# Equivariant graph layer: node projections, gathered edge messages, segment sums, gated update

A Trainium2 kernel in raw Bass, and a series of changes to it. Each change is traced through the code, then its result is given.

The first stage walks 12,500 node rows in 24 steps of four 128-row blocks plus a rest of two: SP loads `xq`, the vector engine forms mean and variance, the scalar engine normalizes with ReLU, and the tensor engine transposes and multiplies by `w_nodes` into two tables. The second stage repeats a block for `passes` windows; each block covers 65 quads of four 768-edge slots and a tail, with Pool gathering table rows, the tensor and scalar engines running the radial network, and the vector engine building `msg`. A one-hot matmul sums the messages in `ps_agg`, and the vector engine adds the sums into two neighbouring column blocks of `agg`. The last stage turns sums into means, applies the second linear map and a tanh gate, and writes `out`. Within a block the engines run separate programs, ordered against each other by counted semaphores, with many buffers rotating over two or four slots.

## The inputs

The reference program's inputs, by name, type and shape:

~~~text
x: float32 [12500, 128]
src: int32 [200000]
dst: int32 [200000]
edge_attr_4: float32 [200000, 4]
edge_weight: float32 [200000]
node_vec1: float32 [12500, 1]
L0_gnn_sc_ws: float32 [32, 32]
L0_gnn_sc_wv: float32 [32, 32]
L0_gnn_lin1_ws: float32 [32, 32]
L0_gnn_lin1_wv: float32 [32, 32]
L0_gnn_fc_w1: float32 [8, 64]
L0_gnn_fc_w2: float32 [64, 64]
L0_gnn_fc_w3: float32 [64, 128]
L0_gnn_lin2_ws: float32 [64, 32]
L0_gnn_lin2_wv: float32 [64, 32]
L0_gnn_alpha_w: float32 [64, 1]
~~~

## The kernel

This version passes the check below. Parts that the changes do not touch are left out, as marked.

~~~python
from contextlib import ExitStack
import numpy as np
import concourse.bass as bass
from concourse import mybir
F32 = mybir.dt.float32
I32 = mybir.dt.int32
ALU = mybir.AluOpType
ACT = mybir.ActivationFunctionType
AX_X = mybir.AxisListType.X
P = 128
NODES, DIM = 12500, 128
EDGES = 200000
MUL, RBF, HID = 32, 8, 64
CUTOFF = 6.0
EPS = 1e-5
TILES = 6
GROUP = TILES * P
SLOTS = 4
QUAD = SLOTS * GROUP
ITERS = EDGES // QUAD
assert EDGES - ITERS * QUAD <= GROUP
HALF = QUAD // 2
SEGS = 16
SEG = QUAD // SEGS
UNIT = 2 * SEG
UNITS = HALF // UNIT
EDGES_PAD = (ITERS + 2) * QUAD
DCOLS = EDGES_PAD // P
GROUPS = (ITERS + 1) * SLOTS
OFFSET = [(u % 2) * HALF + (u // 2) * GROUP for u in range(SLOTS)]
NO_NODE = 1 << 20
NBLK = -(-NODES // P)
NB = 4
STEPS = NBLK // NB
REST = NBLK - STEPS * NB
REST_ROWS = [min(P, NODES - (STEPS * NB + j) * P) for j in range(REST)]
MSG = 8 * MUL
COLS = MSG + 1
TINY = 2e-5
FAR = 65536.0
ROUND = 1.5 * 2 ** 23
TURN = float(np.nextafter(np.float32(2 * np.pi), np.float32(0)))
def at_least(eng, sem, value):
    if not isinstance(value, int) or value > 0:
        eng.wait_ge(sem, value)
def gnn_kernel(nc, x, src, dst, sh, dist, node_vec, sc_ws, sc_wv, lin1_ws, lin1_wv,
               fc_w1, fc_w2, fc_w3, lin2_ws, lin2_wv, alpha_w, out):
    lin_table = nc.dram_tensor("lin_table", [NODES, DIM], F32, kind="Internal").ap()
    sc_table = nc.dram_tensor("sc_table", [NODES, DIM], F32, kind="Internal").ap()
    a_table = nc.dram_tensor("a_table", [EDGES_PAD], F32, kind="Internal").ap()
    q_table = nc.dram_tensor("q_table", [EDGES_PAD], F32, kind="Internal").ap()
    key_table = nc.dram_tensor("key_table", [GROUPS * GROUP], F32, kind="Internal").ap()
    def node_rows(table, step):
        return table[bass.ds(step * (NB * P), NB * P), :].rearrange("(b p) d -> p b d", p=P)
    def rest_rows(table, j):
        lo = (STEPS * NB + j) * P
        return table[lo:lo + REST_ROWS[j], :]
    def group_blocks():
        return [(b, min(P, GROUPS - b * P)) for b in range(-(-GROUPS // P))]
    GB = len(group_blocks())
    with ExitStack() as top:
        def sb(name, shape, dt=F32, ctx=top):
            return ctx.enter_context(nc.sbuf_tensor(name, shape, dt))
# ... lines 64 to 72 left out
        w_alpha = sb("w_alpha", [2 * MUL, 1])
        attr_lin = sb("attr_lin", [P, NBLK])
        attr_lin2 = sb("attr_lin2", [P, NBLK])
        dst_f = sb("dst_f", [P, GB, GROUP])
        row1 = sb("row1", [P, GB, GROUP])
        win_lo = sb("win_lo", [P, GB])
        win_hi = sb("win_hi", [P, GB])
        at_lo = sb("at_lo", [P, GROUPS])
        at_hi = sb("at_hi", [P, GROUPS])
        blk_f = sb("blk_f", [1, GROUPS])
        blk_i = sb("blk_i", [1, GROUPS], I32)
        passes_i = sb("passes_i", [1, 1], I32)
        with ExitStack() as st:
            def s1(name, shape, dt=F32):
                return sb(name, shape, dt, st)
            def sem(name):
                return st.enter_context(nc.semaphore(name))
            XB = 4
# ... lines 91 to 109 left out
            ones = s1("ones", [P, P])
            attr_raw = s1("attr_raw", [NBLK, P])
            dst_i = s1("dst_i", [P, GB, GROUP], I32)
            least = s1("least", [P, GB])
# ... lines 114 to 128 left out
            psT = st.enter_context(nc.psum_tensor("psT", [P, 2, NB * P], F32))
            psN = st.enter_context(nc.psum_tensor("psN", [P, 2, NB, 2 * DIM], F32))
            psW = st.enter_context(nc.psum_tensor("psW", [P, 512], F32))
            psA = st.enter_context(nc.psum_tensor("psA", [P, 512], F32))
            x_in = [sem(f"x_in{b}") for b in range(XB)]
            stored = [sem(f"stored{b}") for b in range(XB)]
            dist_in, dst_in, attr_in = sem("dist_in"), sem("dst_in"), sem("attr_in")
            w_nodes_in, w_edges_in, tables_out = sem("w_nodes_in"), sem("w_edges_in"), sem("tables_out")
            zeroed, shaped, iotas, ones_set = sem("zeroed"), sem("shaped"), sem("iotas"), sem("ones_set")
            bn_done, aggr_done, var_ready, std_ready = sem("bn_done"), sem("aggr_done"), sem("var_ready"), sem("std_ready")
            rstd_ready, norm_ready, h_ready = sem("rstd_ready"), sem("norm_ready"), sem("h_ready")
            transposed, hT_ready, nodes_done, evacuated = sem("transposed"), sem("hT_ready"), sem("nodes_done"), sem("evacuated")
# ... lines 141 to 144 left out
            UNROLL = XB
            LOOPS = (STEPS - UNROLL) // UNROLL
            PEELED = LOOPS * UNROLL
            with nc.Block() as block:
                @block.sync
                def _(sp):
                    def load_x(t, j):
                        t, b = t + j // XB, j % XB
                        sp.dma_start(xq[:, b], node_rows(x, t * XB + b)).then_inc(x_in[b], 16)
                    def load_rest():
                        b = STEPS % XB
                        for r in range(REST):
                            sp.dma_start(xq[0:REST_ROWS[r], b, r], rest_rows(x, r)).then_inc(x_in[b], 16)
                    def store(t, b):
                        sp.wait_ge(evacuated, t * XB + b + 1)
                        sp.dma_start(node_rows(lin_table, t * XB + b), node_out[:, b, :, 0:DIM]).then_inc(stored[b], 16)
                        sp.dma_start(node_rows(sc_table, t * XB + b), node_out[:, b, :, DIM:]).then_inc(stored[b], 16)
                    for j in range(XB):
                        load_x(0, j)
                    sp.wait_ge(zeroed, 1)
                    sp.dma_start(attr_raw[0:NBLK - 1, :], node_vec[0:(NBLK - 1) * P, :].rearrange("(b p) o -> b (p o)", p=P)).then_inc(attr_in, 16)
                    sp.dma_start(attr_raw[NBLK - 1:NBLK, 0:NODES - (NBLK - 1) * P],
                                 node_vec[(NBLK - 1) * P:, :].rearrange("(b p) o -> b (p o)", b=1)).then_inc(attr_in, 16)
                    for b, n in group_blocks():
                        sp.dma_start(dst_i[0:n, b, :], dst[b * P * GROUP:(b * P + n) * GROUP].rearrange("(g e) -> g e", e=GROUP)).then_inc(dst_in, 16)
                    sp.dma_start(d_in[:], dist.rearrange("(p c) -> p c", p=P)).then_inc(dist_in, 16)
                    with sp.Fori(0, LOOPS) as t:
                        for j in range(UNROLL):
                            sp.wait_ge(h_ready, t * UNROLL + j + 1)
                            load_x(t, j + XB)
                            store(t, j)
# ... lines 176 to 194 left out
                def _(pool):
                    pool.memset(attr_raw[:], 0.0).then_inc(zeroed, 1)
                    pool.memset(w_nodes[:], 0.0).then_inc(zeroed, 1)
                    pool.memset(ident[:], 0.0).then_inc(zeroed, 1)
# ... lines 199 to 233 left out
                def _(act):
                    act.wait_ge(zeroed, 2)
                    for c, (ws, wv) in enumerate(((lin1_ws, lin1_wv), (sc_ws, sc_wv))):
                        act.dma_start(w_nodes[0:MUL, c * DIM:c * DIM + MUL], ws).then_inc(w_nodes_in, 16)
                        for m in range(3):
                            lo = c * DIM + (m + 1) * MUL
                            act.dma_start(w_nodes[MUL + m:DIM:3, lo:lo + MUL], wv).then_inc(w_nodes_in, 16)
                    def sqrt(t, j):
                        n, b = t * UNROLL + j, j % 2
                        act.wait_ge(var_ready, n + 1)
                        act.activation(std[:, b, :], var_eps[:, b, :], ACT.Sqrt).then_inc(std_ready, 1)
                    def normalize(t, j, blocks=NB):
                        n, b = t * UNROLL + j, j % 2
                        act.wait_ge(norm_ready, n + 1)
                        at_least(act, transposed, n - 1)
                        for k in range(blocks):
                            last = act.activation(h[:, b, k, :], xq[:, j % XB, k, :], ACT.Relu,
                                                  bias=shift[:, b, k:k + 1], scale=rstd[:, b, k:k + 1])
                        last.then_inc(h_ready, 1)
                    def evacuate(t, j, blocks=NB):
                        n, b = t * UNROLL + j, j % XB
                        act.wait_ge(nodes_done, n + 1)
                        at_least(act, stored[b], 32 * (t + j // XB))
                        for k in range(blocks):
                            blk = n * NB + k
                            last = act.activation(node_out[:, b, k, :], psN[:, j % 2, k, :], ACT.Copy,
                                                  scale=attr_lin[:, bass.ds(blk, 1)])
                        last.then_inc(evacuated, 1)
                    def step(t, j):
                        n = t * UNROLL + j
                        ahead = not isinstance(n, int)
                        if ahead or n + 1 <= STEPS:
                            normalize(t, j + 1, NB if ahead or n + 1 < STEPS else REST)
                        if ahead or n + 2 <= STEPS:
                            sqrt(t, j + 2)
                        evacuate(t, j, NB if ahead or n < STEPS else REST)
                    sqrt(0, 0)
                    sqrt(0, 1)
                    normalize(0, 0)
                    act.wait_ge(attr_ready, 2)
                    with act.Fori(0, LOOPS) as t:
                        for j in range(UNROLL):
                            step(t, j)
                    for n in range(PEELED, STEPS + 1):
                        step(n // UNROLL, n % UNROLL)
                    act.wait_ge(dist_in, 16)
                    act.activation(d_abs[:], d_in[:], ACT.Abs).then_inc(abs_ready, 1)
                    act.wait_ge(dist_step, 4)
                    act.activation(turns[:], turns[:], ACT.Sin, scale=-TURN).then_inc(cos_ready, 1)
                @block.tensor
                def _(pe):
                    def turn(t, j, blocks=NB):
                        n, b = t * UNROLL + j, j % 2
                        pe.wait_ge(h_ready, n + 1)
                        at_least(pe, hT_ready, n - 1)
                        for k in range(blocks):
                            last = pe.transpose(psT[:, b, k * P:(k + 1) * P], h[:, b, k, :], ident[:])
                        last.then_inc(transposed, 1)
                    def product(t, j, blocks=NB):
                        n, b = t * UNROLL + j, j % 2
                        pe.wait_ge(hT_ready, n + 1)
                        at_least(pe, evacuated, n - 1)
                        for k in range(blocks):
                            last = pe.matmul(psN[:, b, k, :], hT[:, b, k * P:(k + 1) * P], w_nodes[:], start=True, stop=True)
                        last.then_inc(nodes_done, 1)
                    pe.wait_ge(shaped, 1)
                    pe.wait_ge(attr_in, 32)
                    pe.transpose(psA[:, 0:NBLK], attr_raw[:], ident[0:NBLK, 0:NBLK]).then_inc(attr_turned, 1)
                    turn(0, 0)
                    pe.wait_ge(w_nodes_in, 16 * 8)
                    for j in range(UNROLL):
                        product(0, j)
                        turn(0, j + 1)
                    with pe.Fori(1, LOOPS) as t:
                        for j in range(UNROLL):
                            product(t, j)
                            turn(t, j + 1)
                    for n in range(PEELED, STEPS + 1):
                        product(n // UNROLL, n % UNROLL, NB if n < STEPS else REST)
                        if n < STEPS:
                            turn(n // UNROLL, n % UNROLL + 1, NB if n + 1 < STEPS else REST)
                    pe.wait_ge(ones_set, 1)
                    pe.wait_ge(diag_ready, GB)
                    for b, n in group_blocks():
                        last = pe.matmul(psW[:, b * P:b * P + n], ones[0:n, :], base_diag[0:n, b, 0:n], start=True, stop=True)
                    last.then_inc(spread, 1)
                    pe.wait_ge(win_step, 8 * GB + 1)
                    pe.wait_ge(attr_ready, 2)
                    pe.matmul(psA[0:1, 0:P], widest[:], ident[:], start=True, stop=True).then_inc(span_row, 1)
                @block.vector
                def _(dve):
# ... lines 325 to 337 left out
                    dve.wait_ge(attr_turned, 1)
                    dve.tensor_scalar(attr_lin[:], psA[:, 0:NBLK], float(MUL ** -0.5), None, ALU.mult).then_inc(attr_ready, 1)
                    dve.tensor_scalar(attr_lin2[:], psA[:, 0:NBLK], float((2 * MUL) ** -0.5), None, ALU.mult).then_inc(attr_ready, 1)
                    def stats(t, j, blocks=NB):
                        n, b = t * UNROLL + j, j % 2
                        landed = 16 * (t + j // XB + 1)
                        dve.wait_ge(x_in[j % XB], landed if blocks == NB else landed - 16 + 16 * REST)
                        for k in range(NB):
                            dve.bn_stats(bn[:, b, k, :], xq[:, j % XB, k, :]).then_inc(bn_done, 1)
                        dve.wait_ge(bn_done, n * NB + NB)
                        dve.nop(nofuse=True)
                        for k in range(NB):
                            dve.bn_aggr(mean_var[:, b, k, :], bn[:, b, k, :]).then_inc(aggr_done, 1)
                        dve.wait_ge(aggr_done, n * NB + NB)
                        dve.tensor_scalar(var_eps[:, b, :], mean_var[:, b, :, 1], EPS, None, ALU.add).then_inc(var_ready, 1)
                    def scales(t, j):
                        n, b = t * UNROLL + j, j % 2
                        dve.wait_ge(std_ready, n + 1)
                        at_least(dve, h_ready, n - 1)
                        dve.reciprocal(rstd[:, b, :], std[:, b, :]).then_inc(rstd_ready, 1)
                        dve.wait_ge(rstd_ready, n + 1)
                        dve.scalar_tensor_tensor(out=shift[:, b, :], in0=mean_var[:, b, :, 0], scalar=-1.0, in1=rstd[:, b, :],
                                                 op0=ALU.mult, op1=ALU.mult).then_inc(norm_ready, 1)
                    def copy_hT(t, j, blocks=NB):
                        n, b = t * UNROLL + j, j % 2
                        dve.wait_ge(transposed, n + 1)
                        at_least(dve, nodes_done, n - 1)
                        dve.tensor_copy(hT[:, b, 0:blocks * P], psT[:, b, 0:blocks * P]).then_inc(hT_ready, 1)
                    def step(t, j):
                        n = t * UNROLL + j
                        ahead = not isinstance(n, int)
                        copy_hT(t, j, NB if ahead or n < STEPS else REST)
                        if ahead or n + 2 <= STEPS:
                            stats(t, j + 2, NB if ahead or n + 2 < STEPS else REST)
                            scales(t, j + 2)
                    stats(0, 0)
                    stats(0, 1)
                    scales(0, 0)
                    scales(0, 1)
                    for j in range(UNROLL):
                        step(0, j)
                    with dve.Fori(1, LOOPS) as t:
                        for j in range(UNROLL):
                            step(t, j)
                    for n in range(PEELED, STEPS + 1):
                        step(n // UNROLL, n % UNROLL)
                    win = 0
                    dve.wait_ge(dst_in, 16 * GB)
                    dve.wait_ge(ones_set, 4)
                    for b, n in group_blocks():
                        dve.tensor_copy(dst_f[0:n, b, :], dst_i[0:n, b, :]).then_inc(win_step, 1)
# ... lines 389 to 412 left out
                    dve.wait_ge(win_step, win + 6)
                    dve.tensor_scalar(at_lo[:], off_f[:], part_f[:, 0:1], None, ALU.is_le).then_inc(win_step, 1)
                    dve.tensor_scalar(at_hi[:], off_f[:], part_f[:, 0:1], None, ALU.is_gt).then_inc(win_step, 1)
                    dve.tensor_scalar(blk_f[:], blk0_i[:], -1.0, None, ALU.add).then_inc(win_step, 1)
                    dve.wait_ge(span_row, 1)
# ... lines 418 to 445 left out
                    dve.tensor_scalar(w3[:], w3[:], float(HID ** -0.5), None, ALU.mult).then_inc(const_step, 1)
        passes = nc.values_load(passes_i[0:1, 0:1], min_val=1, max_val=NBLK)
        with ExitStack() as st:
            def s2(name, shape, dt=F32):
                return sb(name, shape, dt, st)
            sems = []
            def sem(name):
                sems.append(st.enter_context(nc.semaphore(name)))
                return sems[-1]
# ... lines 455 to 469 left out
            dot = s2("dot", [P, TILES, MUL])
            w_sh0 = s2("w_sh0", [P, TILES, 2, MUL])
            w_s = s2("w_s", [P, TILES, MUL])
            msg = s2("msg", [P, TILES, COLS])
            ps_rbf = st.enter_context(nc.psum_tensor("ps_rbf", [P, 2, 256], F32))
            ps_h1 = st.enter_context(nc.psum_tensor("ps_h1", [P, 2, 512], F32))
            ps_h2 = st.enter_context(nc.psum_tensor("ps_h2", [P, 2, 512], F32))
            ps_w = st.enter_context(nc.psum_tensor("ps_w", [P, 8 * P], F32))
            ps_agg = st.enter_context(nc.psum_tensor("ps_agg", [P, 512], F32))
            key_step, key_out, ones_col = sem("key_step"), sem("key_out"), sem("ones_col")
            src_in = [sem(f"src_in{u}") for u in range(SLOTS)]
            key_in = [sem(f"key_in{u}") for u in range(SLOTS)]
            harm_in = [sem(f"harm_in{u}") for u in range(SLOTS)]
            gathered = [sem(f"gathered{u}") for u in range(SLOTS)]
            aq_in, blk_ready = sem("aq_in"), sem("blk_ready")
            rbf_spread, k_ready, frac_ready, sine_ready, rbf_ready = (
                sem("rbf_spread"), sem("k_ready"), sem("frac_ready"), sem("sine_ready"), sem("rbf_ready"))
            h1_done, h1_ready, h2_done, h2_ready = sem("h1_done"), sem("h1_ready"), sem("h2_done"), sem("h2_ready")
            w_ready, w_read, lin_read, msg_ready, sums_ready = (
                sem("w_ready"), sem("w_read"), sem("lin_read"), sem("msg_ready"), sem("sums_ready"))
            onehot_ready, lin_sh_ready, dot2_ready, dot_ready = (
                sem("onehot_ready"), sem("lin_sh_ready"), sem("dot2_ready"), sem("dot_ready"))
            w_sh0_ready, w_s_ready, o11_ready, o00_ready = (
                sem("w_sh0_ready"), sem("w_s_ready"), sem("o11_ready"), sem("o00_ready"))
            lo_added, hi_added = sem("lo_added"), sem("hi_added")
            def w_part(i):
                return ps_w[:, 0:TILES * P].rearrange("p (t w c) -> p t w c", t=TILES, c=MUL)[:, :, i, :]
            def sh_part(u, m):
                return harm[:, u, :, m].unsqueeze(2).to_broadcast([P, TILES, MUL])
            def sh_vec(u):
                return harm[:, u, :, 1:4].unsqueeze(3).to_broadcast([P, TILES, 3, MUL])
            def lin_s(u):
                return lin_g[:, u, :, 0:MUL]
            def lin_v(u):
                return lin_g[:, u, :, MUL:].rearrange("p t (m c) -> p t m c", m=3)
            msg_o00, msg_o11 = msg[:, :, 0:MUL], msg[:, :, MUL:2 * MUL]
            msg_vec = msg[:, :, 2 * MUL:MSG].rearrange("p t (m o c) -> p t m o c", m=3, o=2)
            msg_o01, msg_o10 = msg_vec[:, :, :, 0, :], msg_vec[:, :, :, 1, :]
            def spread_m(ap):
                return ap.unsqueeze(2).to_broadcast([P, TILES, 3, MUL])
            with nc.Fori(0, passes):
                with nc.Block() as block:
                    @block.sync
                    def _(sp):
                        def edges(i, u):
                            return bass.ds(i * QUAD + OFFSET[u], GROUP)
                        def load_src(i, u):
                            sp.dma_start(src_ix[:, u, :], src[edges(i, u)].rearrange("(p j) -> p j", j=TILES)).then_inc(src_in[u], 16)
                        def load_harm(i, u):
                            sp.dma_start(harm[:, u], sh[edges(i, u), :].rearrange("(p j) m -> p j m", j=TILES)).then_inc(harm_in[u], 16)
                        def load_key(i, u):
                            sp.dma_start(key[:, u, :], key_table[edges(i, u)].rearrange("(p j) -> p j", j=TILES)).then_inc(key_in[u], 16)
                        def load_aq(i):
                            for k, table in enumerate((a_table, q_table)):
                                sp.dma_start(aq[:, k, :], table[bass.ds(i * QUAD, QUAD)].rearrange("(s c) -> s c", s=SEGS)).then_inc(aq_in, 16)
                        for u in range(SLOTS):
# ... lines 526 to 529 left out
                        for b, n in group_blocks():
                            sp.wait_ge(key_step, 3 + 2 * (b + 1))
                            sp.dma_start(key_table[b * P * GROUP:(b * P + n) * GROUP].rearrange("(g e) -> g e", e=GROUP),
                                         key_all[0:n, b, :]).then_inc(key_out, 16)
                        sp.wait_ge(key_out, 16 * GB)
                        for u in range(SLOTS):
                            load_key(0, u)
                        sp.wait_ge(rbf_spread, 1)
                        load_aq(1)
                        with sp.Fori(0, ITERS) as i:
                            for u in range(SLOTS):
                                sp.wait_ge(gathered[u], 16 * TILES * (i + 1))
# ... lines 542 to 550 left out
                            sp.wait_ge(src_in[u], 16 * (ITERS + 1))
                            sp.wait_ge(key_in[u], 16 * (ITERS + 1))
                            sp.wait_ge(harm_in[u], 16 * (ITERS + 1))
                    @block.gpsimd
                    def _(pool):
                        def gather(i, u, first=False):
                            pool.wait_ge(src_in[u], 16 * (i + 1))
                            if not first:
                                pool.wait_ge(lin_read, i * SLOTS + u - SLOTS + 1)
                            pool.nop(nofuse=True)
                            for j in range(TILES):
                                pool.indirect_dma_start(
                                    lin_g[:, u, j, :], None, lin_table,
                                    bass.IndirectOffsetOnAxis(ap=src_ix[:, u, j:j + 1], axis=0)).then_inc(gathered[u], 16)
                        for u in range(SLOTS):
                            gather(0, u, first=True)
                        with pool.Fori(1, ITERS) as i:
                            for u in range(SLOTS):
                                gather(i, u)
                        gather(ITERS, 0)
                    @block.tensor
                    def _(pe):
                        def spread_aq(i):
                            pe.wait_ge(aq_in, 32 * (i + 1))
                            at_least(pe, rbf_ready, i)
                            pe.matmul(ps_rbf[:, 0, 0:SEG], sel_freq[:], aq[:, 0, :], start=True, stop=True)
                            pe.matmul(ps_rbf[:, 1, 0:SEG], sel_one[:], aq[:, 1, :], start=True, stop=True).then_inc(rbf_spread, 1)
                        def layer1(i, k):
                            if k == 0:
                                pe.wait_ge(rbf_ready, i + 1)
                            at_least(pe, h1_ready, i * UNITS + k - 1)
                            for half in range(2):
                                mm = pe.matmul(ps_h1[:, k % 2, half * SEG:(half + 1) * SEG], w1[:, 2 * k + half, :], rbf[:],
                                               start=True, stop=True)
                            mm.then_inc(h1_done, 1)
                        def layer2(i, k):
                            pe.wait_ge(h1_ready, i * UNITS + k + 1)
                            at_least(pe, h2_ready, i * UNITS + k - 1)
                            pe.matmul(ps_h2[:, k % 2, 0:UNIT], w2[:], h1[:, k % 2, :], start=True, stop=True).then_inc(h2_done, 1)
                        def layer3(i, u):
                            units = 2 * (u // 2) + 2
                            pe.wait_ge(h2_ready, i * UNITS + units)
                            at_least(pe, w_read, i * SLOTS + u)
                            half = slice((u % 2) * HID, (u % 2) * HID + HID)
                            cols = h2[half, (u // 2) * GROUP:(u // 2 + 1) * GROUP].rearrange("p (c j) -> p j c", j=TILES)
                            for j in range(TILES):
                                mm = pe.matmul(ps_w[:, j * P:(j + 1) * P], cols[:, j, :], w3[half, :], start=True, stop=True)
                            mm.then_inc(w_ready, 1)
                        def segment_sum(i, u):
                            pe.wait_ge(msg_ready, i * SLOTS + u + 1)
                            for j in range(TILES):
                                mm = pe.matmul(ps_agg[:, 0:COLS], onehot[:, u % 2, j, :], msg[:, j, :],
                                               start=(j == 0), stop=(j == TILES - 1))
                            mm.then_inc(sums_ready, 1)
# ... lines 605 to 613 left out
                        layer3(0, 0)
                        with pe.Fori(0, ITERS) as i:
                            spread_aq(i + 1)
                            layer3(i, 1)
# ... lines 618 to 634 left out
                    def _(act):
                        def sines(i):
                            act.wait_ge(frac_ready, i + 1)
                            act.activation(sine[:], frac[:], ACT.Sin, scale=-TURN).then_inc(sine_ready, 1)
                        def silu1(i, k):
                            act.wait_ge(h1_done, i * UNITS + k + 1)
                            at_least(act, h2_done, i * UNITS + k - 1)
                            act.activation(h1[:, k % 2, :], ps_h1[:, k % 2, 0:UNIT], ACT.Silu,
                                           scale=float(RBF ** -0.5)).then_inc(h1_ready, 1)
                        def silu2(i, k):
                            act.wait_ge(h2_done, i * UNITS + k + 1)
                            at_least(act, w_ready, i * SLOTS - SLOTS + 2 * (k // 2) + 2)
                            act.activation(h2[:, k * UNIT:(k + 1) * UNIT], ps_h2[:, k % 2, 0:UNIT], ACT.Silu,
                                           scale=float(HID ** -0.5)).then_inc(h2_ready, 1)
# ... lines 649 to 656 left out
                        silu2(0, 3)
                        with act.Fori(0, ITERS) as i:
                            sines(i + 1)
                            silu1(i + 1, 0)
# ... lines 661 to 665 left out
                            silu2(i + 1, 2)
                            silu2(i + 1, 3)
                    @block.vector
                    def _(dve):
                        dve.tensor_scalar(win_lo[:], win_lo[:], float(P), None, ALU.add).then_inc(key_step, 1)
                        dve.tensor_scalar(blk_f[:], blk_f[:], 1.0, None, ALU.add).then_inc(key_step, 1)
                        dve.wait_ge(key_step, 2)
                        dve.tensor_scalar(win_hi[:], win_lo[:], float(P), None, ALU.add).then_inc(key_step, 1)
                        dve.tensor_scalar(blk_i[:], blk_f[:], float(NBLK - 1), None, ALU.min).then_inc(blk_ready, 1)
                        dve.memset(msg[:, :, MSG:COLS], 1.0).then_inc(ones_col, 1)
                        dve.wait_ge(key_step, 3)
                        for b, n in group_blocks():
                            dve.scalar_tensor_tensor(out=key_all[0:n, b, :], in0=dst_f[0:n, b, :], scalar=win_hi[0:n, b:b + 1],
                                                     in1=row1[0:n, b, :], op0=ALU.is_lt, op1=ALU.mult).then_inc(key_step, 1)
                            dve.wait_ge(key_step, 4 + 2 * b)
                            dve.scalar_tensor_tensor(out=key_all[0:n, b, :], in0=dst_f[0:n, b, :], scalar=win_lo[0:n, b:b + 1],
                                                     in1=key_all[0:n, b, :], op0=ALU.is_ge, op1=ALU.mult).then_inc(key_step, 1)
                        def fractions(i):
                            dve.wait_ge(rbf_spread, i + 1)
                            dve.tensor_scalar(k_turn[:], ps_rbf[:, 0, 0:SEG], ROUND, None, ALU.add).then_inc(k_ready, 1)
                            dve.wait_ge(k_ready, i + 1)
                            dve.scalar_tensor_tensor(out=frac[:], in0=k_turn[:], scalar=ROUND, in1=ps_rbf[:, 0, 0:SEG],
                                                     op0=ALU.subtract, op1=ALU.subtract).then_inc(frac_ready, 1)
                        def basis(i):
                            dve.wait_ge(sine_ready, i + 1)
                            at_least(dve, h1_done, i * UNITS)
                            dve.tensor_tensor(rbf[:], sine[:], ps_rbf[:, 1, 0:SEG], ALU.mult).then_inc(rbf_ready, 1)
                        def early(i, u):
                            n = i * SLOTS + u
                            dve.wait_ge(key_in[u], 16 * (i + 1))
                            dve.tensor_tensor(onehot[:, u % 2], iota1[:].unsqueeze(1).to_broadcast([P, TILES, P]),
                                              key[:, u, :].unsqueeze(2).to_broadcast([P, TILES, P]), ALU.is_equal).then_inc(onehot_ready, 1)
                            dve.wait_ge(gathered[u], 16 * TILES * (i + 1))
                            dve.wait_ge(harm_in[u], 16 * (i + 1))
                            dve.tensor_tensor(lin_sh[:], lin_v(u), sh_vec(u), ALU.mult).then_inc(lin_sh_ready, 1)
                            dve.wait_ge(lin_sh_ready, n + 1)
                            dve.tensor_tensor(dot2[:], lin_sh[:, :, 0, :], lin_sh[:, :, 1, :], ALU.add).then_inc(dot2_ready, 1)
                            dve.wait_ge(dot2_ready, n + 1)
                            dve.tensor_tensor(dot[:], dot2[:], lin_sh[:, :, 2, :], ALU.add).then_inc(dot_ready, 1)
# ... lines 705 to 715 left out
                            dve.tensor_tensor(msg_o00, w_sh0[:, :, 0, :], lin_s(u), ALU.mult).then_inc(o00_ready, 1)
                            dve.tensor_tensor(msg_o10, spread_m(w_sh0[:, :, 1, :]), lin_v(u), ALU.mult).then_inc(lin_read, 1)
                            dve.wait_ge(w_s_ready, n + 1)
                            dve.tensor_tensor(msg_o01, spread_m(w_s[:]), sh_vec(u), ALU.mult).then_inc(msg_ready, 1)
                        def accumulate(i, u):
                            n = i * SLOTS + u
                            g = i * SLOTS + OFFSET[u] // GROUP
                            blk = dve.value_load(blk_i[0:1, bass.ds(g, 1)], min_val=0, max_val=NBLK - 1)
                            dve.wait_ge(sums_ready, n + 1)
                            if u or not isinstance(n, int):
                                dve.wait_ge(hi_added, n)
                            for k, (part, added) in enumerate(((at_lo, lo_added), (at_hi, hi_added))):
                                rows = agg[:, bass.ds(blk * COLS + k * COLS, COLS)]
                                dve.scalar_tensor_tensor(out=rows, in0=ps_agg[:, 0:COLS], scalar=part[:, bass.ds(g, 1)],
                                                         in1=rows, op0=ALU.mult, op1=ALU.add).then_inc(added, 1)
                        fractions(0)
                        basis(0)
                        dve.wait_ge(blk_ready, 1)
                        dve.wait_ge(ones_col, 1)
                        early(0, 0)
                        with dve.Fori(0, ITERS) as i:
                            for u in range(SLOTS):
                                if u == 1:
                                    fractions(i + 1)
                                late(i, u)
                                if u == 1:
                                    basis(i + 1)
                                early(i + (u + 1) // SLOTS, (u + 1) % SLOTS)
# ... lines 744 to 749 left out
        with ExitStack() as st:
            def s3(name, shape, dt=F32):
                return sb(name, shape, dt, st)
            def sem(name):
                return st.enter_context(nc.semaphore(name))
# ... lines 755 to 757 left out
            inv = s3("inv", [P, 2, NB])
            mean = s3("mean", [P, 2, NB, MSG])
            meanT = s3("meanT", [P, 2, 2, NB * P])
            pre = s3("pre", [P, 2, NB])
# ... lines 762 to 765 left out
            ps_mT = st.enter_context(nc.psum_tensor("ps_mT", [P, 2, NB * P], F32))
            ps_l2 = st.enter_context(nc.psum_tensor("ps_l2", [P, 2, NB, DIM], F32))
            ps_al = st.enter_context(nc.psum_tensor("ps_al", [P, 2, 512], F32))
# ... lines 769 to 774 left out
            PRE = 2
            LOOPS = (STEPS - 2 - PRE) // 2
            AFTER = PRE + 2 * LOOPS
            def blocks_of(n):
                return REST if isinstance(n, int) and n == STEPS else NB
            def agg_step(n):
                k = blocks_of(n)
                return agg[:, bass.ds(n * (NB * COLS), k * COLS)].rearrange("p (b c) -> p b c", c=COLS)
            def steps(eng, body):
                for n in range(PRE):
                    body(n, n % 2)
                with eng.Fori(0, LOOPS) as t:
                    for j in range(2):
                        body(t * 2 + (PRE + j), (PRE + j) % 2)
                for n in range(AFTER, STEPS + 1):
                    body(n, n % 2)
            def within(n):
                return not isinstance(n, int) or 0 <= n <= STEPS
            with nc.Block() as block:
                @block.sync
                def _(sp):
                    def load(n, b):
                        if blocks_of(n) == NB:
                            sp.dma_start(x3[:, b], node_rows(x, n)).then_inc(in3[b], 16)
                            sp.dma_start(sc3[:, b], node_rows(sc_table, n)).then_inc(in3[b], 16)
                        else:
                            for r in range(REST):
                                sp.dma_start(x3[0:REST_ROWS[r], b, r], rest_rows(x, r)).then_inc(in3[b], 16)
                                sp.dma_start(sc3[0:REST_ROWS[r], b, r], rest_rows(sc_table, r)).then_inc(in3[b], 16)
                    def body(n, b):
                        sp.wait_ge(res_v, n + 1)
                        if within(n + 2):
                            load(n + 2, b)
                        if blocks_of(n) == NB:
                            sp.dma_start(node_rows(out, n), res[:, b]).then_inc(out3[b], 16)
                        else:
                            for r in range(REST):
                                sp.dma_start(rest_rows(out, r), res[0:REST_ROWS[r], b, r]).then_inc(out3[b], 16)
# ... lines 813 to 819 left out
                def _(dve):
                    def inverse(n, b):
                        if not within(n):
                            return
                        k = blocks_of(n)
                        at_least(dve, mean_ready, n - 1)
                        dve.tensor_scalar(count[:, b, 0:k], agg_step(n)[:, :, MSG], 1.0, None, ALU.max).then_inc(count_ready, 1)
                        dve.wait_ge(count_ready, n + 1)
                        dve.reciprocal(inv[:, b, 0:k], count[:, b, 0:k]).then_inc(inv_ready, 1)
                    def update(n, b):
                        if not within(n):
                            return
                        k = blocks_of(n)
# ... lines 833 to 860 left out
                    def means(n, b):
                        if not within(n):
                            return
                        act.wait_ge(inv_ready, n + 1)
                        at_least(act, mT_done, n - 1)
                        for j in range(blocks_of(n)):
                            last = act.activation(mean[:, b, j, :], agg_step(n)[:, j, 0:MSG], ACT.Copy, scale=inv[:, b, j:j + 1])
                        last.then_inc(mean_ready, 1)
                    def body(n, b):
                        k = blocks_of(n)
                        act.wait_ge(mT_done, n + 1)
                        at_least(act, l2_done, n - 1)
                        act.activation(meanT[:, b, 1, 0:k * P], ps_mT[:, 1, 0:k * P], ACT.Copy).then_inc(mT_hi, 1)
                        means(n + 1, 1 - b)
                        act.wait_ge(pre_ready, n + 1)
                        at_least(act, gain_ready, n - 1)
                        act.activation(alpha[:, b, 0:k], pre[:, b, 0:k], ACT.Tanh).then_inc(alpha_ready, 1)
# ... lines 878 to 880 left out
                def _(pe):
                    def turn(n, b):
                        if not within(n):
                            return
                        pe.wait_ge(mean_ready, n + 1)
                        at_least(pe, mT_lo, n)
                        at_least(pe, mT_hi, n)
                        for j in range(blocks_of(n)):
                            for c in range(2):
                                last = pe.transpose(ps_mT[:, c, j * P:(j + 1) * P], mean[:, b, j, c * P:(c + 1) * P], ident[:])
                        last.then_inc(mT_done, 1)
# ... lines 892 to 912 left out
                        def vec(t, order):
                            return t[:, b, 0:k, MUL:].rearrange(order, m=3)
# ... lines 915 to 917 left out
def kernel(x, src, dst, edge_attr_4, edge_weight, node_vec1, L0_gnn_sc_ws, L0_gnn_sc_wv, L0_gnn_lin1_ws, L0_gnn_lin1_wv,
# ... lines 919 to 921 left out
    def padded(a, n, fill):
        a = np.ascontiguousarray(a)
        return np.concatenate([a, np.full((n - a.shape[0],) + a.shape[1:], fill, a.dtype)])
# ... lines 925 to 933 left out
    for name, a in inputs.items():
        arrays[f"in_{name}"] = np.ascontiguousarray(a)
        args.append(nc.dram_tensor(f"in_{name}", arrays[f"in_{name}"].shape, mybir.dt.from_np(arrays[f"in_{name}"].dtype),
                                   kind="ExternalInput").ap())
    args.append(nc.dram_tensor("out_dram", (NODES, DIM), F32, kind="ExternalOutput").ap())
# ... lines 939 to 941 left out
~~~

## The check

Each version is built for the chip and then run in the instruction-level simulator with its race detector on. The run must end, and the outputs must be finite and agree with the reference within bounds. A version can fail by a data race (a PSUM bank conflict among them), a semaphore race, a deadlock, NaN or inf, wrong values, a read of memory that it has not written, or a refusal by the build. The simulator fills memory that was never written with NaN and refuses most reads of bytes that still belong to an earlier tile.

## Change 1, to the kernel above

~~~diff
--- before.py
+++ after.py
@@ -476,7 +476,7 @@
             ps_h2 = st.enter_context(nc.psum_tensor("ps_h2", [P, 2, 512], F32))
             ps_w = st.enter_context(nc.psum_tensor("ps_w", [P, 8 * P], F32))
             ps_agg = st.enter_context(nc.psum_tensor("ps_agg", [P, 512], F32))
-            key_step, key_out, ones_col = sem("key_step"), sem("key_out"), sem("ones_col")
+            key_step, key_out = sem("key_step"), sem("key_out")
             src_in = [sem(f"src_in{u}") for u in range(SLOTS)]
             key_in = [sem(f"key_in{u}") for u in range(SLOTS)]
             harm_in = [sem(f"harm_in{u}") for u in range(SLOTS)]
@@ -491,7 +491,7 @@
                 sem("onehot_ready"), sem("lin_sh_ready"), sem("dot2_ready"), sem("dot_ready"))
             w_sh0_ready, w_s_ready, o11_ready, o00_ready = (
                 sem("w_sh0_ready"), sem("w_s_ready"), sem("o11_ready"), sem("o00_ready"))
-            lo_added, hi_added = sem("lo_added"), sem("hi_added")
+            lo_added, agg_ready = sem("lo_added"), sem("agg_ready")
             def w_part(i):
                 return ps_w[:, 0:TILES * P].rearrange("p (t w c) -> p t w c", t=TILES, c=MUL)[:, :, i, :]
             def sh_part(u, m):
@@ -672,7 +672,7 @@
                         dve.wait_ge(key_step, 2)
                         dve.tensor_scalar(win_hi[:], win_lo[:], float(P), None, ALU.add).then_inc(key_step, 1)
                         dve.tensor_scalar(blk_i[:], blk_f[:], float(NBLK - 1), None, ALU.min).then_inc(blk_ready, 1)
-                        dve.memset(msg[:, :, MSG:COLS], 1.0).then_inc(ones_col, 1)
+                        dve.memset(msg[:, :, MSG:COLS], 1.0).then_inc(agg_ready, 1)
                         dve.wait_ge(key_step, 3)
                         for b, n in group_blocks():
                             dve.scalar_tensor_tensor(out=key_all[0:n, b, :], in0=dst_f[0:n, b, :], scalar=win_hi[0:n, b:b + 1],
@@ -722,16 +722,14 @@
                             g = i * SLOTS + OFFSET[u] // GROUP
                             blk = dve.value_load(blk_i[0:1, bass.ds(g, 1)], min_val=0, max_val=NBLK - 1)
                             dve.wait_ge(sums_ready, n + 1)
-                            if u or not isinstance(n, int):
-                                dve.wait_ge(hi_added, n)
-                            for k, (part, added) in enumerate(((at_lo, lo_added), (at_hi, hi_added))):
+                            dve.wait_ge(agg_ready, n + 1)
+                            for k, (part, added) in enumerate(((at_lo, lo_added), (at_hi, agg_ready))):
                                 rows = agg[:, bass.ds(blk * COLS + k * COLS, COLS)]
                                 dve.scalar_tensor_tensor(out=rows, in0=ps_agg[:, 0:COLS], scalar=part[:, bass.ds(g, 1)],
                                                          in1=rows, op0=ALU.mult, op1=ALU.add).then_inc(added, 1)
                         fractions(0)
                         basis(0)
                         dve.wait_ge(blk_ready, 1)
-                        dve.wait_ge(ones_col, 1)
                         early(0, 0)
                         with dve.Fori(0, ITERS) as i:
                             for u in range(SLOTS):
~~~

The change replaces `ones_col` and `hi_added` with one semaphore, `agg_ready`, raised by the `msg` memset and each `at_hi` add; `accumulate` waits on it and the wait before `early(0, 0)` goes. Two things are to be checked: whether the memset of `msg[:, :, MSG:COLS]` is ordered before `segment_sum(0, 0)` reads it, and whether `agg_ready` at `n + 1` implies all `n` earlier `at_hi` adds finished.

`dve.memset(msg[:, :, MSG:COLS], 1.0)` writes column 256 of `msg`; the products in `late` fill columns 0 to 255. The reader, `segment_sum(0, 0)`, begins with `pe.wait_ge(msg_ready, i * SLOTS + u + 1)`, which is 1, and the `msg_o01` product raises that semaphore. Memset and product share the vector queue. The Trainium skill's VectorE pages call it in-order and report one intervening instruction as enough for a later Vector instruction to see a write. Here many intervene, and the engine also stops at `dve.wait_ge(key_step, 4 + 2 * b)`, whose count comes from a `key_all` product issued behind the memset. `msg_ready` therefore covers column 256.

`agg_ready` gets 1 from the memset, issued ahead of every `accumulate`, and 1 from each `at_hi` add. The wait for `n + 1`, less the memset's 1, needs `n` adds, one for each of `accumulate` 0 to n - 1. The `at_lo` add of a step precedes its `at_hi` add in the queue, so it is covered too. At n = 0 the wait is 1, which the memset alone supplies, so nothing blocks.

Verdict: it passes the check.

Result: the version passed the check.

## Change 2, to the kernel above

~~~diff
--- before.py
+++ after.py
@@ -344,9 +344,8 @@
                         dve.wait_ge(x_in[j % XB], landed if blocks == NB else landed - 16 + 16 * REST)
                         for k in range(NB):
                             dve.bn_stats(bn[:, b, k, :], xq[:, j % XB, k, :]).then_inc(bn_done, 1)
-                        dve.wait_ge(bn_done, n * NB + NB)
-                        dve.nop(nofuse=True)
                         for k in range(NB):
+                            dve.wait_ge(bn_done, n * NB + k + 1)
                             dve.bn_aggr(mean_var[:, b, k, :], bn[:, b, k, :]).then_inc(aggr_done, 1)
                         dve.wait_ge(aggr_done, n * NB + NB)
                         dve.tensor_scalar(var_eps[:, b, :], mean_var[:, b, :, 1], EPS, None, ALU.add).then_inc(var_ready, 1)
@@ -557,7 +556,6 @@
                             pool.wait_ge(src_in[u], 16 * (i + 1))
                             if not first:
                                 pool.wait_ge(lin_read, i * SLOTS + u - SLOTS + 1)
-                            pool.nop(nofuse=True)
                             for j in range(TILES):
                                 pool.indirect_dma_start(
                                     lin_g[:, u, j, :], None, lin_table,
~~~

The change replaces the single `bn_done` wait and `nop` in `stats` with one wait before each `bn_aggr`, and drops the `nop` before the indirect DMAs in `gather`. Two things are to be checked: whether all `TILES` DMAs of a `gather` stay behind its `src_in[u]` and `lin_read` waits, and whether `bn_done` at `n * NB + k + 1` means block `k` of `bn` is written.

`gather(i, u)` issues six indirect DMAs that read `src_ix[:, u, j:j + 1]` and write `lin_g[:, u, j, :]`. Ahead of them in the same Pool program stand both waits (in round 0, where `first` is true, the `src_in[u]` wait alone). The Trainium skill's DMA page says that a semaphore wait happens on the issuing sequencer before dispatch, so none of the six is dispatched while either is unmet; the `nop` raised no semaphore. `src_in[u]` rises by 16 per load, so `16 * (i + 1)` means index load `i` has landed. `lin_read` at `i * SLOTS + u - SLOTS + 1` counts through `late(i - 1, u)`, whose `msg_o10` product has then read `lin_v(u)`, behind `msg_o00` reading `lin_s(u)`.

Each `stats` call issues four `bn_stats`, even for the rest step, and each raises `bn_done` by 1. Calls run in order of `n`, so 4n counts precede call `n`. The vector queue is strict FIFO, so count `n * NB + k + 1` is reached by number `k` of this call. `bn_aggr` `k` reads `bn[:, b, k, :]`, exactly the block that instruction wrote.

Verdict: it passes the check.

Result: the version passed the check.

## Change 3, on top of change 1

~~~diff
--- before.py
+++ after.py
@@ -271,7 +271,9 @@
                     sqrt(0, 1)
                     normalize(0, 0)
                     act.wait_ge(attr_ready, 2)
-                    with act.Fori(0, LOOPS) as t:
+                    for j in range(UNROLL):
+                        step(0, j)
+                    with act.Fori(1, LOOPS) as t:
                         for j in range(UNROLL):
                             step(t, j)
                     for n in range(PEELED, STEPS + 1):
@@ -344,9 +346,8 @@
                         dve.wait_ge(x_in[j % XB], landed if blocks == NB else landed - 16 + 16 * REST)
                         for k in range(NB):
                             dve.bn_stats(bn[:, b, k, :], xq[:, j % XB, k, :]).then_inc(bn_done, 1)
-                        dve.wait_ge(bn_done, n * NB + NB)
-                        dve.nop(nofuse=True)
                         for k in range(NB):
+                            dve.wait_ge(bn_done, n * NB + k + 1)
                             dve.bn_aggr(mean_var[:, b, k, :], bn[:, b, k, :]).then_inc(aggr_done, 1)
                         dve.wait_ge(aggr_done, n * NB + NB)
                         dve.tensor_scalar(var_eps[:, b, :], mean_var[:, b, :, 1], EPS, None, ALU.add).then_inc(var_ready, 1)
~~~

The change unrolls the first iteration of the scalar engine's node loop, starting its `Fori` at 1, and gives each `bn_aggr` in `stats` its own `bn_done` wait in place of one wait and a `nop`. Two things are to be checked: whether `bn_done` at `n * NB + k + 1` covers the `bn` block read, and whether the peeled `step(0, j)` calls keep every step's work and wait thresholds.

Every `stats` call issues four `bn_stats`, because its loop runs over `range(NB)` whatever `blocks` is, and each adds 1 to `bn_done`. Calls come in order of `n`, so 4n counts lie before call `n`. The vector queue is strict FIFO, so `dve.wait_ge(bn_done, n * NB + k + 1)` opens when `bn_stats` `k` of this call has completed. `bn_aggr` `k` reads `bn[:, b, k, :]` alone, the block that instruction wrote.

In the scalar program `LOOPS` is (24 - 4) // 4 = 5. The peeled calls take n = 0 to 3, `Fori(1, LOOPS)` takes 4 to 19 and the tail takes 20 to 24: 25 steps, each once. With `t` = 0, `ahead` is False, but `n + 1 <= STEPS` and `n + 2 <= STEPS` hold for n up to 3, and both block counts come out as `NB`. So `normalize(0, j + 1)`, `sqrt(0, j + 2)` and `evacuate(0, j)` all run. `at_least` drops only thresholds of 0: `transposed` at j = 0 and `stored[b]` at 32 * 0. At j = 1 to 3 the `transposed` waits are 1 to 3.

Verdict: it passes the check.

Result: the version passed the check.

## Change 4, on top of change 2

~~~diff
--- before.py
+++ after.py
@@ -161,8 +161,8 @@
                         sp.dma_start(node_rows(sc_table, t * XB + b), node_out[:, b, :, DIM:]).then_inc(stored[b], 16)
                     for j in range(XB):
                         load_x(0, j)
+                    sp.dma_start(attr_raw[0:NBLK - 1, :], node_vec[0:(NBLK - 1) * P, :].rearrange("(b p) o -> b (p o)", p=P)).then_inc(attr_in, 16)
                     sp.wait_ge(zeroed, 1)
-                    sp.dma_start(attr_raw[0:NBLK - 1, :], node_vec[0:(NBLK - 1) * P, :].rearrange("(b p) o -> b (p o)", p=P)).then_inc(attr_in, 16)
                     sp.dma_start(attr_raw[NBLK - 1:NBLK, 0:NODES - (NBLK - 1) * P],
                                  node_vec[(NBLK - 1) * P:, :].rearrange("(b p) o -> b (p o)", b=1)).then_inc(attr_in, 16)
                     for b, n in group_blocks():
@@ -301,10 +301,7 @@
                     pe.transpose(psA[:, 0:NBLK], attr_raw[:], ident[0:NBLK, 0:NBLK]).then_inc(attr_turned, 1)
                     turn(0, 0)
                     pe.wait_ge(w_nodes_in, 16 * 8)
-                    for j in range(UNROLL):
-                        product(0, j)
-                        turn(0, j + 1)
-                    with pe.Fori(1, LOOPS) as t:
+                    with pe.Fori(0, LOOPS) as t:
                         for j in range(UNROLL):
                             product(t, j)
                             turn(t, j + 1)
@@ -373,9 +370,7 @@
                     stats(0, 1)
                     scales(0, 0)
                     scales(0, 1)
-                    for j in range(UNROLL):
-                        step(0, j)
-                    with dve.Fori(1, LOOPS) as t:
+                    with dve.Fori(0, LOOPS) as t:
                         for j in range(UNROLL):
                             step(t, j)
                     for n in range(PEELED, STEPS + 1):
~~~

The change issues the first `attr_raw` load before the wait on `zeroed`, and folds the peeled first iterations of the tensor and vector node loops into `Fori(0, LOOPS)`. Two things are to be checked: whether that load is ordered after the memset of `attr_raw`, and whether the `at_least` thresholds in `product` and `copy_hT` are valid and already met at `t = 0`.

`pool.memset(attr_raw[:], 0.0)` writes all 98 rows of `attr_raw` and raises `zeroed`. The moved `sp.dma_start(attr_raw[0:NBLK - 1, :], ...)` writes rows 0 to 96 of the same buffer. Ahead of it in the SP program stand only four `load_x` calls, which contain no wait. `sp.wait_ge(zeroed, 1)` now follows it and, of the two `attr_raw` loads, covers only that of the last row. Pool and SP are separate instruction streams, so the two writes of rows 0 to 96 have no order. If the memset lands second, zeros replace the loaded values, and `pe.transpose(psA[:, 0:NBLK], ...)` carries them into `psA`, from which `attr_lin` is formed; `attr_in` at 32 shows that the memset and both loads have finished, but not that the memset came before the first load.

In the folded loops `n` is an expression, so the `at_least` in `product` and in `copy_hT` emits its wait at `t` = 0 too, with `n - 1` equal to -1, 0, 1, 2. In value the second asks nothing of counters starting at 0, and the last two are the waits that the peeled code had. Both loops come after the faulty load: the tensor engine first passes `pe.wait_ge(attr_in, 32)`, and the vector engine waits on `attr_turned`, raised behind it. The unordered write of `attr_raw` is met first, a data race.

Verdict: it fails with a data race.

Result: the version failed with a data race.

~~~text
RaceCondition: Single-core race (core 0)
WRITE(attr_raw) without proper synchronization with prior op WRITE(attr_raw) which is Pool instruction #5, but this WRITE is only synchronized with Pool instructions through #4. The current op is SDMA packets on HWDGE queue of SP (qSPDynamicHW) engines 0 (#4 on engine 0).
Prior Instruction I-189 :  PL Memset out=[dt.float32@attr_raw_set:[[128, 98], [1, 128]]] mode=Const constant=0  update:S[zeroed]++1
Current Instruction I-56 :  SP DMACopy out=[dt.float32@attr_raw_set:[[128, 97], [1, 128]]] in=[dt.float32@in_node_vec1_set:[[128, 97], [1, 128]]] queue=qSPDynamicHW mode=Copy oob_is_err=True cce_op=AluOpType.bypass single_packet=False ant_dge_precooked=True  update:S[attr_in]+=16
~~~
